# A change to a kernel

A Trainium2 kernel in raw Bass. Each change is traced through the code before it is run; then its result is given, and at the end why.

## The inputs

The reference program's inputs, by name, type and shape:

~~~text
x: float32 [8, 128, 512]
ctx_4096: float32 [8, 128, 512]
mask_BxSxS2_ff1: float32 [8, 128, 128]
L0_attn_Wq: float32 [512, 512]
L0_attn_bq: float32 [512]
L0_attn_Wk: float32 [512, 512]
L0_attn_bk: float32 [512]
L0_attn_Wv: float32 [512, 512]
L0_attn_bv: float32 [512]
L0_attn_Wo: float32 [512, 512]
L0_attn_bo: float32 [512]
L0_xattn_wq: float32 [512, 4096]
L0_xattn_wk: float32 [512, 1024]
L0_xattn_wv: float32 [512, 1024]
L0_xattn_wo: float32 [4096, 512]
L0_ffn_gate_qweight: int32 [64, 1376]
L0_ffn_gate_scales: float16 [4, 1376]
L0_ffn_gate_zeros: int32 [4, 172]
L0_ffn_up_qweight: int32 [64, 1376]
L0_ffn_up_scales: float16 [4, 1376]
L0_ffn_up_zeros: int32 [4, 172]
L0_ffn_down_qweight: int32 [172, 512]
L0_ffn_down_scales: float16 [11, 512]
L0_ffn_down_zeros: int32 [11, 64]
~~~

## The kernel

This version passes the check below. Parts that the changes do not touch are left out, as marked.

~~~python
from contextlib import ExitStack
import numpy as np
import concourse.bass as bass
from concourse import mybir
ALU = mybir.AluOpType
ACT = mybir.ActivationFunctionType
AX_X = mybir.AxisListType.X
F32 = mybir.dt.float32
F16 = mybir.dt.float16
BF16 = mybir.dt.bfloat16
I32 = mybir.dt.int32
U16 = mybir.dt.uint16
P = 128
NB, S, D = 8, 128, 512
T = NB * S
NK = D // P
HALF = 512
NHALF = T // HALF
BH = HALF // S
# ... lines 20 to 28 left out
E_X = 6
E_W = 8
E_QK = 6
# ... lines 32 to 42 left out
ORDER = ([(0, 0), (1, 0), (0, 1), (1, 1)] + [(g, h) for g in range(2, G - 2) for h in range(NHALF)]
         + [(G - 2, 0), (G - 1, 0), (G - 2, 1), (G - 1, 1)])
T0 = STEPS1 + 6
IDLE = 16
STEPS = len(ORDER) * BH
END = T0 + STEPS
def fill_plan():
    plan = [(STEPS1 - 12, "k", (0,)), (STEPS1 - 11, "o", (0,)), (STEPS1 - 10, "o", (1,)), (STEPS1 - 9, "t", (0, 0))]
    plan += [(STEPS1 - 9, "o", (2,)), (STEPS1 - 8, "t", (0, 1)), (STEPS1 - 8, "o", (3,)), (STEPS1 - 7, "t", (0, 2))]
    plan += [(STEPS1 - 7, "v", (0,)), (STEPS1 - 6, "t", (0, 3))]
    plan += [(STEPS1 - 5 + h, "q", (0, h)) for h in range(QH)]
# ... lines 54 to 60 stand in the diff
        plan += [(s, "q", (block, 0)), (s, "k", (block,)), (s + 1, "q", (block, 1)), (s + 2, "q", (block, 2)),
                 (s + 3, "q", (block, 3)), (s + 3 if block < len(ORDER) - 1 else s + 4, "v", (block,))]
    plan += [(END - 5, "t", (1, 0)), (END - 5, "t", (1, 1)), (END - 4, "t", (1, 2)), (END - 3, "t", (1, 3))]
    plan.sort(key=lambda fill: fill[0])
    return plan
FILLS = fill_plan()
NF = len(FILLS)
ROPES = [f for f, (_, kind, _) in enumerate(FILLS) if kind in "qk"]
BLOCK_OF = {(g, h): n for n, (g, h) in enumerate(ORDER)}
# ... lines 70 to 76 stand in the diff
    return sum(1 for r in ROPES if r < f)
def first_fill(g):
    return min(f for f, (_, kind, what) in enumerate(FILLS) if kind in "kvq" and ORDER[what[0]][0] == g)
def last_fill(g):
    return max(f for f, (_, kind, what) in enumerate(FILLS) if kind in "kvq" and ORDER[what[0]][0] == g)
def last_merge(g):
    return BH * BLOCK_OF[(g, NHALF - 1)] + BH - 1
def weight_plan():
    qkv = {0: [39, 41, 42, 43, 44, 45], 1: [54, 55, 56, 57, 58, 59]}
    out = {0: [50, 52, 60, 61], 1: [T0 + 2, T0 + 3, T0 + 4, T0 + 5]}
    for g in range(2, G):
        s, room = FILLS[last_fill(g - 2)][0] + 1, FILLS[first_fill(g)][0] - FILLS[last_fill(g - 2)][0] - 1
        qkv[g] = [s + p for p in range(6)] if room >= 6 else [s, s, s + 1, s + 1, s + 2, s + 2]
        s = T0 + last_merge(g - 2) + 4
        out[g] = [s + h for h in range(QH)]
    return qkv, out
QKV_SLOT, OUT_SLOT = weight_plan()
W1_SLOT = {(3, 0): 7, (3, 1): 9, (3, 2): 10}
X_SLOT = {0: 10, 1: 12, 2: 14, 3: 15}
CTX_SLOT = {(1, 0): 9, (1, 1): 11, (1, 2): 25, (1, 3): 29}
POOL_CTX_SLOT = {(0, 0): 25, (0, 1): 27, (0, 2): 29, (0, 3): 31}
WO1_SLOT = {0: 35, 1: 39, 2: 41, 3: 43}
TABLE_SLOT, MASK_SLOT, BIAS_SLOT, SCALES_SLOT = 18, 23, 17, 26
# ... lines 100 to 105 stand in the diff
GATE_UP = [(i, 0) for i in range(NSPLIT)] + CODED
WOVEN = [(i, 1) for i in range(NSPLIT)]
PER_WOVEN = 3
CODE_BANK = 0, 1, 6, 7, 0, 1, 2, 3
WOVEN_BANK = 4, 5
GU_POS = {ih: n for n, ih in enumerate(GATE_UP)}
FIRST_LATE = min(n for n, (_, h) in enumerate(GATE_UP) if h == 1)
def is_coded(n):
    return GATE_UP[n][0] >= NSPLIT
def coded_before(n):
# ... lines 116 to 120 left out
CODES_SLOT = {0: T0 + 20, 1: T0 + 48, 2: T0 + 49, 3: T0 + 53, 4: T0 + 62, 5: END + 4}
WEIGHTS_SLOT = {0: T0 + 22, 1: T0 + 50, 2: T0 + 56, 3: T0 + 61}
LOAD_CODES = {0: T0 + 4, 1: T0 + 6}
LOAD_CODES.update({i + 2: slot + 1 for i, slot in CODES_SLOT.items() if slot < T0 + 60})
# ... lines 125 to 127 left out
LAST_TILE = {b: max(v for v in range(STEPS) if ORDER[v // BH][1] * BH + v % BH == b) for b in range(NB)}
def decoder_kernel(nc, x, xT, ctxT, mask, wqT, wkT, wvT, woT, bq, bk, bv, bo, xwq, xwk, xwv, xwo,
                   fq, fs, fz, fc, stack_d, tables_d, ident_d, tri_d, cosq_d, sinq_d, cosk_d, sink_d, shq_d, shz_d, out):
    with ExitStack() as ctx:
        def sem(name):
            return ctx.enter_context(nc.semaphore(name))
        def sb(name, shape, dt, stack=ctx):
            return stack.enter_context(nc.sbuf_tensor(name, shape, dt))
        bank = [ctx.enter_context(nc.psum_tensor(f"bank{i}", [P, 512], F32)) for i in range(8)]
        res = sb("res", [P, NB, D], F32)
        aTh = sb("aTh", [P, NK, T], F16)
        aTl = sb("aTl", [P, NK, T], F16)
        prob = sb("prob", [P, 2, 512], F32)
        pT = sb("pT", [P, 2, 2, 512], F16)
        nmax = sb("nmax", [P, 2, 4], F32)
        ebias = sb("ebias", [P, 2, 4], F32)
        ident = sb("ident", [P, P], F32)
        identb = sb("identb", [P, P], BF16)
        tri = sb("tri", [P, P], BF16)
        mbias = sb("mbias", [P, NB, S], BF16)
        bcol = sb("bcol", [P, 3, NK], F32)
        bcols = sb("bcols", [P, 3, NK], F32)
        cosq = sb("cosq", [P, S], F32)
        sinq = sb("sinq", [P, S], F32)
        cosk = sb("cosk", [P, S], F32)
        sink = sb("sink", [P, S], F32)
        shq = sb("shq", [P, 1], U16)
        shz = sb("shz", [P, PACK], I32)
        rden1 = sb("rden1", [P, 2, HC], F32)
        den2 = sb("den2", [P, 2, QH], F32)
        rden2 = sb("rden2", [P, 2, QH], F32)
        dens = sb("dens", [P, 2, QH], F32)
        lnst, lnst2 = sb("lnst", [P, 2, 6], F32), sb("lnst2", [P, 2, 6], F32)
# ... lines 161 to 166 stand in the diff
            with ExitStack() as place:
                if kb:
                    sb(f"under_{name}", [P, int(kb * 512)], F16, place)
                return sb(name, shape, dt, place)
        qstk = at(0, "qstk", [P, 2, 4, HALF], F16)
        kstk = at(8, "kstk", [P, 2, 2, 4, HALF], F16)
        q1h, q1l = at(24, "q1h", [P, HALF], F16), at(25, "q1l", [P, HALF], F16)
        k1h, k1l = at(26, "k1h", [P, HALF], F16), at(27, "k1l", [P, HALF], F16)
        v1h = at(28, "v1h", [P, 2, BH, HC, HD1 + 1], F16)
        v1l = at(30.25, "v1l", [P, 2, BH, HC, HD1], F16)
# ... lines 177 to 185 left out
        mask_f = at(103.5, "mask_f", [P, NB, S], F32)
# ... lines 187 to 228 left out
        early_in, table_in, res_in, wo1_in, codes_tab_in = (
            sem("early_in"), sem("table_in"), sem("res_in"), sem("wo1_in"), sem("codes_tab_in"))
        w1_in, ctx_in, x_in = sem("w1_in"), [sem("ctx_in0"), sem("ctx_in1")], [sem(f"x_in{k}") for k in range(NK)]
        x_late, w1_first, bias_in = sem("x_late"), [sem(f"w1_first{i}") for i in range(6)], sem("bias_in")
        first_hi, first_lo, idle_zero, idle_done = sem("first_hi"), sem("first_lo"), sem("idle_zero"), sem("idle_done")
        xT_hi, xT_lo, cT_hi, cT_lo = sem("xT_hi"), sem("xT_lo"), sem("cT_hi"), sem("cT_lo")
        consts_ready, mask_ready, res_ready, zeroed, power_set = (
            sem("consts_ready"), sem("mask_ready"), sem("res_ready"), sem("zeroed"), sem("power_set"))
        scaled_bias, wo1_hi, wo1_ready = sem("scaled_bias"), sem("wo1_hi"), sem("wo1_ready")
        w1_hi, w1_lo = sem("w1_hi"), sem("w1_lo")
        piece_scaled, piece_hi = sem("piece_scaled"), sem("piece_hi")
        k1_psum, q1_psum, v1_psum = sem("k1_psum"), sem("q1_psum"), sem("v1_psum")
        k1_f32, q1_f32, v1_hi, v1_lo = sem("k1_f32"), sem("q1_f32"), sem("v1_hi"), sem("v1_lo")
        qk_hi, qk_lo = sem("qk_hi"), sem("qk_lo")
        k1_out, q1_out, stack_in = sem("k1_out"), sem("q1_out"), [sem("stack_in0"), sem("stack_in1")]
        s_psum, nmax_done, ebias_done, exp_done = sem("s_psum"), sem("nmax_done"), sem("ebias_done"), sem("exp_done")
        t_psum, pT_hi, pT_lo = sem("t_psum"), sem("pT_hi"), sem("pT_lo")
        pv_done, rden_done, onrm_done, oT_psum = sem("pv_done"), sem("rden_done"), sem("onrm_done"), sem("oT_psum")
# ... lines 247 to 252 stand in the diff
        fill_psum, fill_free, rope_rot, rope_hi, rope_lo = (
            sem("fill_psum"), sem("fill_free"), sem("rope_rot"), sem("rope_hi"), sem("rope_lo"))
        v2_hi = sem("v2_hi")
        c_seeded = sem("c_seeded")
        c_s, c_nmax, c_ebias, c_exp = sem("c_s"), sem("c_nmax"), sem("c_ebias"), sem("c_exp")
        c_dens, c_rden, c_pnrm, c_pn_hi, c_pn_lo = sem("c_dens"), sem("c_rden"), sem("c_pnrm"), sem("c_pn_hi"), sem("c_pn_lo")
        c_pT_in = [sem("c_pT_in0"), sem("c_pT_in1")]
        c_pv, c_o_hi, c_o_lo, c_wo, c_acc = sem("c_pv"), sem("c_o_hi"), sem("c_o_lo"), sem("c_wo"), sem("c_acc")
        tab_step, tab_ready, tab_out, codes_in = sem("tab_step"), sem("tab_ready"), sem("tab_out"), [sem("codes_in0"), sem("codes_in1")]
        f_nib, f_dif, f_deq, f_whi, f_wlo, f_dlo = (
            sem("f_nib"), sem("f_dif"), sem("f_deq"), sem("f_whi"), sem("f_wlo"), sem("f_dlo"))
        f_gate, f_up, f_gated, f_inter, f_ihi, f_ilo = (
            sem("f_gate"), sem("f_up"), sem("f_gated"), sem("f_inter"), sem("f_ihi"), sem("f_ilo"))
        f_dcode, scales_in, f_yc, f_part, f_pair, f_parts = (
            sem("f_dcode"), sem("scales_in"), sem("f_yc"), sem("f_part"), sem("f_pair"), sem("f_parts"))
        w_gate, w_up, w_gated, w_inter, w_ihi, w_ilo, f_dlo_late = (
            sem("w_gate"), sem("w_up"), sem("w_gated"), sem("w_inter"), sem("w_ihi"), sem("w_ilo"), sem("f_dlo_late"))
        f_code, scol_ready, f_cb, f_left, f_sum, f_total = (
            sem("f_code"), sem("scol_ready"), sem("f_cb"), sem("f_left"), sem("f_sum"), [sem("f_total0"), sem("f_total1")])
        f_y, f_y16, out_done = sem("f_y"), sem("f_y16"), sem("out_done")
        def split_products(pe, out_ap, ah, al, bh, bl, first, last):
            pe.matmul(out_ap, ah, bh, start=first, stop=False)
            pe.matmul(out_ap, ah, bl, start=False, stop=False)
            return pe.matmul(out_ap, al, bh, start=False, stop=last)
        def rope_out(f):
            _, kind, what = FILLS[f]
# ... lines 279 to 286 left out
        def proj_bank(j, which):
            return bank[(3 * j + "kqv".index(which)) % 2]
# ... lines 289 to 298 left out
        def _(sp):
# ... lines 300 to 303 left out
            def keep_rows(j, first, done, counted):
# ... lines 305 to 307 left out
                for i, src in enumerate((k1h, k1l) if first == 0 else (q1h, q1l)):
                    sp.dma_start(stack_d[j % 2, first + i], src[:, :]).then_inc(done, 16)
# ... lines 310 to 313 left out
            def bring_keys(j):
# ... lines 315 to 317 left out
                for slot, part in enumerate((0, 1, 0)):
                    for side in range(2):
                        rows = slice(slot * ROWS + side * HD1, slot * ROWS + (side + 1) * HD1)
# ... lines 321 to 323 left out
            def stack_rows(j):
# ... lines 325 to 330 left out
                for slot, part in enumerate((2, 2, 3)):
                    sp.dma_start(qstk[slot * ROWS:(slot + 1) * ROWS, j % 2, :, :],
# ... lines 333 to 344 left out
            def load_o(g):
                if g == 0:
                    sp.wait_ge(wo1_ready, NK)
                    sp.wait_ge(mask_ready, 1)
                    sp.wait_ge(res_ready, NB)
# ... lines 350 to 360 left out
            def load_codes(i):
                if i == 0:
                    sp.wait_ge(fill_free, find_fill("o", NB - 1) + 1)
                if 2 <= i < DOWN_CODES[0] + 2:
                    sp.wait_ge(f_deq, i - 1)
                if i - 2 in DOWN_CODES:
                    sp.wait_ge(f_dcode, DOWN_CODES.index(i - 2) + 1)
# ... lines 368 to 371 left out
                if i in DOWN_CODES:
                    sp.wait_ge(c_wo, STEPS)
# ... lines 374 to 402 left out
            sp.dma_start(res[:, :, :], x.rearrange("b t d -> t b d")).then_inc(res_in, 16)
# ... lines 404 to 426 left out
            for t in range(STEPS1 - 8, END + 1):
                if 1 <= t - T0:
                    turn_probabilities(t - T0 - 1)
# ... lines 430 to 436 left out
                for i, slot in LOAD_CODES.items():
                    if slot == t:
# ... lines 439 to 441 left out
            for b in range(NB - 1):
                sp.wait_ge(ln_out, 2 * NB + b + 1)
                sp.dma_start(out[b], res[:, b, :]).then_inc(out_done, 16)
            sp.wait_ge(ln_out, 3 * NB)
            sp.dma_start(out[NB - 1, :, 0:D // 2], res[:, NB - 1, 0:D // 2]).then_inc(out_done, 16)
            sp.wait_ge(out_done, 16 * (NB + 1))
        @block.gpsimd
        def _(pool):
# ... lines 450 to 467 left out
            def add_bias(b):
                if b == 0:
                    pool.wait_ge(res_in, 32)
                nc.gpsimd.tensor_tensor(res[:, b, :], res[:, b, :], bo_bc[:, :], ALU.add).then_inc(res_ready, 1)
            pieces_done = 0
            def split_piece(hi, lo, src, lo_done, e=E_W):
                nonlocal pieces_done
                pieces_done += 1
                nc.gpsimd.tensor_scalar(src, src, 2.0 ** e, None, ALU.mult).then_inc(piece_scaled, 1)
# ... lines 477 to 500 left out
            def pieces(t):
                for (half, k), slot in POOL_CTX_SLOT.items():
                    if slot == t:
                        ctx_piece(half, k)
                for (c, i), slot in W1_SLOT.items():
                    if slot == t:
# ... lines 507 to 521 left out
            def rotated_lo(f):
                r = ropes_before(f)
                hi, lo = rope_out(f)
                pool.wait_ge(rope_hi, r + 1)
                nc.gpsimd.tensor_tensor(lo, rot[:, r % 2, :], hi, ALU.subtract).then_inc(rope_lo, 1)
            def p_norm(v):
                pool.wait_ge(c_rden, v + 1)
                nc.gpsimd.tensor_tensor(prob[:, v % 2, :].rearrange("p (h k) -> p h k", h=QH),
                                        prob[:, v % 2, :].rearrange("p (h k) -> p h k", h=QH),
                                        rden2[:, v % 2, :].unsqueeze(2).to_broadcast([P, QH, S]),
                                        ALU.mult).then_inc(c_pnrm, 1)
# ... lines 533 to 535 left out
            def scale_codes(i):
# ... lines 537 to 545 left out
                nc.gpsimd.tensor_tensor(deq[:, i % 2, w], dif[:, i % 2, w], tst[:, i % 2, 1, w], ALU.mult).then_inc(f_deq, 1)
# ... lines 547 to 565 left out
                for p in range(pairs):
                    pool.wait_ge(f_part, len(DOWN_CODES) * b + 2 * p + 2)
                    nc.gpsimd.tensor_tensor(part[:, b % 2, 2 * p, :], part[:, b % 2, 2 * p, :], part[:, b % 2, 2 * p + 1, :],
                                            ALU.add).then_inc(f_pair, 1)
                pool.wait_ge(f_pair, pairs * (b + 1))
                nc.gpsimd.tensor_tensor(part[:, b % 2, 0, :], part[:, b % 2, 0, :], part[:, b % 2, 2, :], ALU.add).then_inc(f_parts, 1)
            def inverse_sd(e):
                pool.wait_ge(ln_aggr, e + 1)
                if e >= 3:
                    pool.wait_ge(ln_out, e - 2)
# ... lines 576 to 581 stand in the diff
                        inverse_sd(layer * NB + b)
            for t in range(FIRST, END + 7):
                j, n, v = t // TILES1, t % TILES1, t - T0
                if 0 < j + 2 < BLOCKS and n == 6:
                    split_keys(j + 2)
                if 0 < j + 1 < BLOCKS and n == 0:
                    split_queries(j + 1)
                inverse_sds(0, t - 1)
                pieces(t)
                if BIAS_SLOT <= t < BIAS_SLOT + NB:
                    add_bias(t - BIAS_SLOT)
# ... lines 593 to 604 stand in the diff
                    if f in ROPES:
                        rotation_sum(f)
                for i in CODES_SLOT:
                    if CODES_SLOT[i] == t:
                        if v < STEPS:
                            p_lo(v)
                        scale_codes(i)
                if t == SCALES_SLOT:
                    pool.wait_ge(table_in, 112)
                    nc.gpsimd.tensor_copy(scol[:, :, :, :].rearrange("p i m k -> p (i m k)"), scol16[:, :]).then_inc(scol_ready, 1)
# ... lines 615 to 630 left out
            for b in range(NB):
                if b + 1 < NB:
                    add_parts(b + 1)
                inverse_sd(2 * NB + b)
        @block.scalar
        def _(act):
            def split_hi(dst, src, e):
                return nc.scalar.activation(dst, src, ACT.Copy, scale=2.0 ** e)
# ... lines 639 to 644 left out
            def k1_out_f32(j):
# ... lines 646 to 651 left out
                column = dict(scale=2.0 ** (E_QK - E_X - E_W), bias=bcols[:, 1, j % NK:j % NK + 1])
                if j == 0:
                    nc.scalar.activation(k1h[:, :], proj_bank(j, "k")[:, :], ACT.Identity, **column).then_inc(first_hi, 1)
                nc.scalar.activation(qkf[:, 0, :], proj_bank(j, "k")[:, :], ACT.Identity, **column).then_inc(k1_f32, 1)
            def q1_out_f32(j):
# ... lines 657 to 661 left out
                column = dict(scale=2.0 ** (E_QK - E_X - E_W), bias=bcols[:, 0, j % NK:j % NK + 1])
                if j == 0:
                    nc.scalar.activation(q1h[:, :], proj_bank(j, "q")[:, :], ACT.Identity, **column).then_inc(first_hi, 1)
                nc.scalar.activation(qkf[:, 1, :], proj_bank(j, "q")[:, :], ACT.Identity, **column).then_inc(q1_f32, 1)
            def v1_out(j):
# ... lines 667 to 669 left out
                nc.scalar.activation(v1h[:, j % 2, :, :, 0:HD1],
                                     proj_bank(j, "v")[:, :].rearrange("p (b h d) -> p b h d", b=BH, h=HC),
                                     ACT.Copy, scale=2.0 ** (E_V1 - E_X - E_W)).then_inc(v1_hi, 1)
            def exps1(u):
# ... lines 674 to 680 left out
                for j in range(4):
                    last = nc.scalar.activation(prob[:, u % 2, j * S:(j + 1) * S],
                                                bank[2 + u % 2][:, j * S:(j + 1) * S], ACT.Exp,
                                                bias=ebias[:, u % 2, j:j + 1], scale=2.0 ** (-2 * E_QK) / 4)
# ... lines 685 to 715 left out
            def rotated_hi(f):
                r, n = ropes_before(f), FILLS[f][2][0]
# ... lines 718 to 722 left out
            def values_hi(f):
                n = FILLS[f][2][0]
# ... lines 725 to 729 left out
            def turned_hi(f):
                b = FILLS[f][2][1]
# ... lines 732 to 745 left out
            def rotations(fills):
                for f in fills:
                    if f in ROPES:
                        rotated_hi(f)
            def bank_splits(fills):
                for f in fills:
                    if FILLS[f][1] == "v":
                        values_hi(f)
                    if FILLS[f][1] == "t":
                        turned_hi(f)
# ... lines 756 to 762 left out
            def bring_first_queries():
                act.wait_ge(q1_out, 32)
                for slot, part in enumerate((2, 2, 3)):
                    act.dma_start(qstk[slot * ROWS:(slot + 1) * ROWS, 0, :, :],
                                  stack_d[0, part].rearrange("(p r) t -> r p t", r=ROWS)).then_inc(stack_in[0], 16)
            with nc.allow_non_contiguous_dma("bias columns"):
                for i, src in enumerate((bq, bk, bv)):
                    act.dma_start(bcol[:, i, :], src.rearrange("(c p) -> p c", p=P)).then_inc(bias_in, 16)
            w1_split_hi(0, 0)
            for k in range(NK):
                x_split_hi(0, k)
            w1_split_hi(0, 1)
            act.wait_ge(bias_in, 48)
            for i, e in enumerate((E_QK, E_QK, E_V1)):
                split_hi(bcols[:, i, :], bcol[:, i, :], e).then_inc(scaled_bias, 1)
# ... lines 778 to 784 stand in the diff
                if 0 <= t < STEPS1:
                    exps1(t)
                if t >= STEPS1 - 2 and t < STEPS1:
                    seed_mask(t - STEPS1 + 2)
                if 1 <= t <= STEPS1:
                    p1_hi(t - 1)
                if j + 2 < BLOCKS and n == 6:
                    k1_out_f32(j + 2)
                if t == FIRST + 3:
                    for i in range(3):
                        w1_split_hi(1, i)
                if j + 1 < BLOCKS and n == 0 and t >= -TILES1:
                    q1_out_f32(j + 1)
                if t == FIRST + 5:
                    keep_first_queries()
                if t == FIRST + TILES1:
                    bring_first_queries()
                if t in (0, 1, 2):
                    w1_split_hi(2, t)
                for k, slot in X_SLOT.items():
                    if slot == t:
# ... lines 806 to 811 stand in the diff
                    act.wait_ge(c_exp, v - 1)
                    act.wait_ge(c_pn_lo, v - 1)
                split_hi(ebias[:, v % 2, :], nmax[:, v % 2, :], -E_QK - E_Q2).then_inc(c_ebias, 1)
                act.wait_ge(c_ebias, v + 1)
                for j in range(QH):
                    last = nc.scalar.activation(prob[:, v % 2, j * S:(j + 1) * S],
                                                bank[2 + v % 2][:, j * S:(j + 1) * S], ACT.Exp,
                                                bias=ebias[:, v % 2, j:j + 1], scale=2.0 ** (-E_QK - E_Q2),
                                                accum_out=den2[:, v % 2, j:j + 1])
                last.then_inc(c_exp, 1)
                act.wait_ge(c_exp, v + 1)
# ... lines 823 to 833 left out
            def weights_hi(i):
# ... lines 835 to 837 left out
                if i == 3:
                    act.wait_ge(rope_lo, len(ROPES))
# ... lines 840 to 844 left out
            def leave_bank(n, m, k):
# ... lines 846 to 851 left out
                nc.scalar.activation(left[m][:, k, :], bank[CODE_BANK[4 * m + k]][:, :], ACT.Copy,
                                     scale=scol[:, i - NSPLIT, m, k:k + 1]).then_inc(f_left, 1)
            def gate_silu(n):
# ... lines 855 to 862 left out
                nc.scalar.activation(gated[:, n % 2, :], src[:, :], ACT.Silu, scale=2.0 ** e).then_inc(f_gated, 1)
            def woven_silu(j):
# ... lines 865 to 867 left out
                nc.scalar.activation(gated_w[:, :], bank[WOVEN_BANK[0]][:, :], ACT.Silu,
                                     scale=2.0 ** (-E_X - E_W)).then_inc(w_gated, 1)
            def woven_hi(j):
                i, half = WOVEN[j]
                act.wait_ge(w_inter, j + 1)
                nc.scalar.activation(inh[i][:, half * HALF:(half + 1) * HALF], gated_w[:, :], ACT.Copy).then_inc(w_ihi, 1)
            def inter_hi(n):
                i, half = GATE_UP[n]
                act.wait_ge(f_inter, n + 1)
                nc.scalar.activation(inh[i][:, half * HALF:(half + 1) * HALF], gated[:, n % 2, :],
                                     ACT.Copy).then_inc(f_ihi, 1)
            for t in range(T0, END + 7):
# ... lines 880 to 892 stand in the diff
                    o_hi(v - 2)
                bank_splits([f for f in fills_at(t)[:1] if FILLS[f][1] == "t" and f not in turned_first(t)])
                bank_splits(fills_at(t)[1:])
                if t in LATE_TURN:
                    late_turned_hi(LATE_TURN[t])
                for i in WEIGHTS_SLOT:
                    if WEIGHTS_SLOT[i] == t:
                        weights_hi(i)
                for n in GU_USE:
                    if GU_USE[n] == t:
                        gate_silu(n)
                        if n + 1 < len(GU_USE):
                            inter_hi(n)
            for n in range(len(GU_USE), len(GATE_UP)):
                i, half = GATE_UP[n]
                leave_bank(n, 0, 0)
# ... lines 909 to 920 left out
            act.wait_ge(ln_out, 3 * NB + 1)
            act.dma_start(out[NB - 1, :, D // 2:D], res[:, NB - 1, D // 2:D]).then_inc(out_done, 16)
        @block.vector
        def _(dve):
            def split_lo(dst, src, hi, e):
                return nc.vector.scalar_tensor_tensor(out=dst, in0=src, scalar=2.0 ** e, in1=hi,
                                                      op0=ALU.mult, op1=ALU.subtract)
# ... lines 928 to 930 left out
            def ctx_split(half, k):
                cols, pieces = slice(half * HALF, (half + 1) * HALF), list(CTX_SLOT).index((half, k)) + 1
                dve.wait_ge(ctx_in[half], 16)
                nc.vector.tensor_scalar(cTh[:, k, cols], xs[half][:, k, :], 2.0 ** E_X, None, ALU.mult).then_inc(cT_hi, 1)
                dve.wait_ge(cT_hi, pieces)
                split_lo(cTl[:, k, cols], xs[half][:, k, :], cTh[:, k, cols], E_X).then_inc(cT_lo, 1)
            def wo1_split(k):
                dve.wait_ge(wo1_in, 16)
                nc.vector.tensor_scalar(woTh[:, k, :], woTs[:, k, :], 2.0 ** E_W, None, ALU.mult).then_inc(wo1_hi, 1)
# ... lines 940 to 958 left out
            def normalise(w):
# ... lines 960 to 965 left out
                nc.vector.tensor_tensor(onrm[:, w % 2, :].rearrange("p (h d) -> p h d", h=HC), o[:, :, 0:HD1],
                                        rden1[:, w % 2, :].unsqueeze(2).to_broadcast([P, HC, HD1]),
                                        ALU.mult).then_inc(onrm_done, 1)
            def turned_out(j):
                c, half = j % NK, j // NK
                cols, bias = slice(half * HALF, (half + 1) * HALF), bcols[:, 2, c:c + 1]
                dve.wait_ge(oT_psum, (j + 1) * BH)
                nc.vector.tensor_scalar(oTh[:, c, cols], bank[6][:, :], bias, None, ALU.add).then_inc(oT_hi, 1)
                dve.wait_ge(oT_hi, j + 1)
                nc.vector.scalar_tensor_tensor(out=oTl[:, c, cols], in0=bank[6][:, :], scalar=bias, in1=oTh[:, c, cols],
                                               op0=ALU.add, op1=ALU.subtract).then_inc(oT_lo, 1)
            def statistics(layer, b):
                e = layer * NB + b
                if layer == 0:
                    dve.wait_ge(fill_free, find_fill("o", b) + 1)
                elif layer == 1:
                    dve.wait_ge(c_acc, LAST_TILE[b] + 1)
                else:
# ... lines 984 to 989 stand in the diff
                dve.wait_ge(ln_rs, e + 1)
                nc.vector.tensor_scalar(r, r, lnmv[:, e % 3, 0:1], lnrs[:, e % 3, :], ALU.subtract,
                                        ALU.mult).then_inc(ln_out, 1)
            def add_self(f):
                b = FILLS[f][2][0]
                dve.wait_ge(fill_psum, f + 1)
                dve.wait_ge(res_ready, b + 1)
                nc.vector.scalar_tensor_tensor(out=res[:, b, :], in0=bank[f % 2][:, :], scalar=2.0 ** (-E_V1 - E_W),
                                               in1=res[:, b, :], op0=ALU.mult, op1=ALU.add).then_inc(fill_free, 1)
            def turned_lo(f):
                layer, b = FILLS[f][2]
                dve.wait_ge(xt_hi, sum(1 for k in FILLS[:f + 1] if k[1] == "t"))
# ... lines 1002 to 1011 left out
            def rotation_parts(f):
                r = ropes_before(f)
                cos, sin, e = (cosk, sink, E_QK) if FILLS[f][1] == "k" else (cosq, sinq, E_Q2)
# ... lines 1015 to 1018 left out
                for dst, src, to, table in ((rcos, every, every, cos), (rsin, hi, lo, sin), (rsin, lo, hi, sin)):
                    last = nc.vector.scalar_tensor_tensor(
                        out=as_batches(dst[to, r % 2, :]), in0=as_batches(bank[f % 2][src, :]), scalar=2.0 ** (e - E_X - E_W),
                        in1=by_batch(table, src), op0=ALU.mult, op1=ALU.mult)
                last.then_inc(fill_free, 1)
            def values_lo(f):
                n = FILLS[f][2][0]
# ... lines 1026 to 1028 left out
            def consume(f):
                kind = FILLS[f][1]
                if kind in "kq":
                    rotation_parts(f)
                if kind == "v":
                    values_lo(f)
                if kind == "t":
                    turned_lo(f)
                if kind == "o":
                    add_self(f)
                    statistics(0, FILLS[f][2][0])
# ... lines 1040 to 1045 left out
            def o_weight_lo(g, h):
                dve.wait_ge(xo_hi, QH * (g - len(POOL_OUT)) + h + 1)
                split_lo(xol[:, g % 2, h, :], xos[:, h, :], xoh[:, g % 2, h, :], E_W).then_inc(xo_lo, 1)
            def weight_pieces(t):
                for g in range(len(POOL_QKV), G):
                    for piece in range(6):
                        if QKV_SLOT[g][piece] == t:
                            qkv_lo(g, piece)
                for g in range(len(POOL_OUT), G):
                    for h in range(QH):
                        if OUT_SLOT[g][h] == t:
# ... lines 1057 to 1063 stand in the diff
                if v >= 2:
                    dve.wait_ge(c_exp, v - 1)
                nc.vector.tensor_reduce(nmax[:, v % 2, :], bank[2 + v % 2][:, :].rearrange("p (h k) -> p h k", h=QH),
                                        AX_X, ALU.max, negate=True).then_inc(c_nmax, 1)
            def row_sum_inverse(v):
                dve.wait_ge(c_dens, v + 1)
                nc.vector.reciprocal(rden2[:, v % 2, :], dens[:, v % 2, :]).then_inc(c_rden, 1)
            def o_lo(v):
                dve.wait_ge(c_o_hi, v + 1)
                if v >= 2:
# ... lines 1074 to 1076 left out
            def add_out(v):
                r = res[:, batch_of(v), :]
                dve.wait_ge(c_wo, v + 1)
                if v < BH:
                    dve.wait_ge(ln_out, batch_of(v) + 1)
                nc.vector.scalar_tensor_tensor(out=r, in0=bank[6 + v % 2][:, :], scalar=2.0 ** (-E_V2 - E_W),
                                               in1=r, op0=ALU.mult, op1=ALU.add).then_inc(c_acc, 1)
# ... lines 1084 to 1089 left out
            def table_scales():
                nc.vector.tensor_scalar(sw[:, :], ts[:, :], 2.0 ** E_W, None, ALU.mult).then_inc(tab_ready, 1)
# ... lines 1092 to 1123 left out
            def add_bank(n, m, k):
# ... lines 1125 to 1130 left out
                nc.vector.scalar_tensor_tensor(out=total[m][:, :], in0=bank[CODE_BANK[banks]][:, :],
                                               scalar=scol[:, i - NSPLIT, m, k:k + 1],
                                               in1=(left[m][:, 0, :] if k == 2 else total[m][:, :]),
                                               op0=ALU.mult, op1=ALU.add).then_inc(f_total[m], 1)
            def gate_times_up(n):
# ... lines 1136 to 1142 left out
                nc.vector.scalar_tensor_tensor(out=gated[:, n % 2, :], in0=up[:, :], scalar=2.0 ** e, in1=gated[:, n % 2, :],
                                               op0=ALU.mult, op1=ALU.mult).then_inc(f_inter, 1)
# ... lines 1145 to 1161 left out
            for t in range(FIRST, T0):
# ... lines 1163 to 1174 left out
                for f in turned_first(t):
                    consume(f)
# ... lines 1177 to 1185 left out
                for k, slot in X_SLOT.items():
                    if slot == t - 1:
                        x_split_lo(1, k)
                for (half, k), slot in CTX_SLOT.items():
                    if slot == t:
                        ctx_split(half, k)
                for k, slot in WO1_SLOT.items():
                    if slot == t:
# ... lines 1194 to 1197 left out
                if t == MASK_SLOT:
                    dve.wait_ge(table_in, 112)
                    nc.vector.tensor_scalar(mbias[:, :, :], mask_f[:, :, :], 0.0, NEG, ALU.is_equal,
                                            ALU.mult).then_inc(mask_ready, 1)
                weight_pieces(t - 1)
                for f in fills_at(t):
                    if f not in turned_first(t):
                        consume(f)
            for t in range(T0, END + 7):
                v = t - T0
                if 4 <= v < STEPS + 4:
                    add_out(v - 4)
                if v < STEPS:
                    row_max(v)
                if 4 <= v < STEPS + 4 and LAST_TILE[batch_of(v - 4)] == v - 4:
# ... lines 1213 to 1219 stand in the diff
                    row_sum_inverse(v)
                for f in fills_at(t)[:1]:
                    if f not in early:
                        consume(f)
# ... lines 1224 to 1230 stand in the diff
                    if WEIGHTS_SLOT.get(i) == t:
                        weights_lo(i)
                    if CODES_SLOT[i] == t:
                        digits(i)
                        differences(i)
                for n in GU_USE:
                    if GU_USE[n] == t:
                        gate_times_up(n)
            def finish(n):
                add_bank(n, 1, 2)
                add_bank(n, 1, 3)
                gate_times_up(n)
            def woven_times_up(j):
                dve.wait_ge(w_up, j + 1)
                dve.wait_ge(w_gated, j + 1)
                nc.vector.scalar_tensor_tensor(out=gated_w[:, :], in0=bank[WOVEN_BANK[1]][:, :], scalar=2.0 ** (E_I - E_X - E_W),
                                               in1=gated_w[:, :], op0=ALU.mult, op1=ALU.mult).then_inc(w_inter, 1)
# ... lines 1248 to 1260 left out
            def scale_part(b, e):
# ... lines 1262 to 1265 left out
                nc.vector.scalar_tensor_tensor(out=part[:, b % 2, e, :], in0=part_bank(use)[:, :], scalar=2.0 ** (-E_I - E_W),
                                               in1=wds[DOWN_CODES[e]][:, :], op0=ALU.mult, op1=ALU.mult).then_inc(f_part, 1)
            def add_ffn(b):
                dve.wait_ge(f_y, b + 1)
                dve.wait_ge(f_parts, b + 1)
                nc.vector.scalar_tensor_tensor(out=yh[:, b % 2, :], in0=bank[WOVEN_BANK[b % 2]][:, :], scalar=2.0 ** (-E_I - E_W),
                                               in1=part[:, b % 2, 0, :], op0=ALU.mult, op1=ALU.add).then_inc(f_y16, 1)
                dve.wait_ge(f_y16, b + 1)
                nc.vector.tensor_tensor(res[:, b, :], res[:, b, :], yh[:, b % 2, :], ALU.add).then_inc(ln_sum, 1)
# ... lines 1275 to 1277 left out
            def add_ffn_half(b, m):
# ... lines 1279 to 1282 left out
                nc.vector.scalar_tensor_tensor(out=yh[:, b % 2, cols], in0=last_bank(m)[:, cols], scalar=2.0 ** (-E_I - E_W),
                                               in1=part[:, b % 2, 0, cols], op0=ALU.mult, op1=ALU.add).then_inc(f_y16, 1)
                dve.wait_ge(f_y16, b + 1 + m)
                nc.vector.tensor_tensor(res[:, b, cols], res[:, b, cols], yh[:, b % 2, cols], ALU.add).then_inc(ln_sum, 1)
                dve.wait_ge(ln_sum, b + 1 + m)
                nc.vector.bn_stats(lnst2[:, m, :], res[:, b, cols]).then_inc(ln_stat, 1)
            def normalised_half(b, m):
                e, r = 2 * NB + b, res[:, b, m * D // 2:(m + 1) * D // 2]
                dve.wait_ge(ln_rs, e + 1)
                nc.vector.tensor_scalar(r, r, lnmv[:, e % 3, 0:1], lnrs[:, e % 3, :], ALU.subtract,
                                        ALU.mult).then_inc(ln_out, 1)
            for b in range(NB - 1):
                add_ffn(b)
                statistics(2, b)
                if b + 2 < NB:
                    for e in range(len(DOWN_CODES)):
                        scale_part(b + 2, e)
                if b == NB - 2:
                    add_ffn_half(NB - 1, 0)
                normalised(2, b)
            e = 3 * NB - 1
            add_ffn_half(NB - 1, 1)
            dve.wait_ge(ln_stat, e + 2)
            nc.vector.bn_aggr(lnmv[:, e % 3, :], lnst2[:, :, :].rearrange("p m s -> p (m s)")).then_inc(ln_aggr, 1)
            for m in range(2):
                normalised_half(NB - 1, m)
        @block.tensor
        def _(pe):
# ... lines 1311 to 1320 left out
            def project_part(dst, wh, wl, cols, part, first=False):
                for k in (2 * part, 2 * part + 1):
                    if first:
# ... lines 1324 to 1327 left out
            def keys1(j, part):
# ... lines 1329 to 1335 left out
                last = project_part(proj_bank(j, "k")[:, :], w1h[c][:, 0, :, :], w1l[c][:, 0, :, :], cols, part,
                                    first=(j == 0))
# ... lines 1338 to 1402 left out
            def fill(f):
                _, kind, what = FILLS[f]
# ... lines 1405 to 1438 left out
                else:
                    layer, b = what
                    pe.wait_ge(ln_out, layer * NB + b + 1)
                    for k in range(NK):
                        last = pe_.transpose(dst[:, k * P:(k + 1) * P], res[:, b, k * P:(k + 1) * P], ident[:, :])
                last.then_inc(fill_psum, 1)
            def late_turn(b):
                pe.wait_ge(ln_out, NB + b + 1)
                if b >= BH + 2:
                    pe.wait_ge(late_lo, b - BH - 1)
                elif b == BH:
                    pe.wait_ge(c_o_lo, STEPS - 1)
                else:
                    pe.wait_ge(c_o_lo, STEPS)
                for k in range(NK):
                    last = pe_.transpose(bank[4 + b % 2][:, k * P:(k + 1) * P], res[:, b, k * P:(k + 1) * P], ident[:, :])
                last.then_inc(late_psum, 1)
            def scores(v):
                n = v // BH
                t = slice(v % BH * S, (v % BH + 1) * S)
                if v % BH == 0:
                    pe.wait_ge(rope_lo, 1 + max(ropes_before(f) for f in ROPES if FILLS[f][2][0] == n))
# ... lines 1461 to 1494 left out
            def gate_or_up(n, m):
                i, half = GATE_UP[n]
                if m == 0:
# ... lines 1498 to 1500 left out
                    if n == 1:
                        pe.wait_ge(c_exp, STEPS)
# ... lines 1503 to 1507 left out
            def bank_free(c, p):
# ... lines 1509 to 1515 left out
                elif m == 0:
                    pe.wait_ge(c_acc, STEPS)
# ... lines 1518 to 1565 left out
            def down(b):
# ... lines 1567 to 1574 left out
                for k in DOWN_SPLIT:
                    if k == DOWN_SPLIT[3] and b == 0:
                        down_codes(0)
                    if k == DOWN_SPLIT[5 if b == 0 else 3] and b + 1 < NB:
# ... lines 1579 to 1582 left out
            def down_last():
                b = NB - 1
# ... lines 1585 to 1597 left out
            for t in range(FIRST, T0):
# ... lines 1599 to 1607 left out
                for f in fills_at(t)[:1]:
                    fill(f)
                if 3 <= t <= STEPS1 + 2:
                    weigh1(t - 3)
                if 1 <= t <= STEPS1:
                    turn1(t - 1)
                if 6 <= t <= STEPS1 + 4 and t % 2 == 0:
                    turn_out1((t - 6) // 2)
                for f in fills_at(t)[1:]:
                    fill(f)
            for t in range(T0, END + 7):
# ... lines 1619 to 1637 stand in the diff
                if t in LATE_TURN:
                    late_turn(LATE_TURN[t])
                if t in EARLY_GU:
                    if v != STEPS + 2:
                        gate_or_up(EARLY_GU[t], 0)
                    gate_or_up(EARLY_GU[t], 1)
            for n in range(len(GU_USE), len(GATE_UP)):
                coded_gate_up(n)
            for b in range(NB - 1):
                down(b)
# ... lines 1648 to 1697 left out
def kernel(**inputs):
# ... lines 1699 to 1710 left out
    out = nc.dram_tensor("out", (NB, S, D), F32, kind="ExternalOutput").ap()
    decoder_kernel(nc, *args, out)
    return run_bass_kernel_spmd(nc, [arrays], core_ids=[0]).results[0]["out"]
~~~

## The check

Each version is built for the chip and then run in the instruction-level simulator with its race detector on. The run must end, and the outputs must be finite and agree with the reference within bounds. A version can fail by a data race, a semaphore race, a deadlock, NaN or inf, wrong values, a read of memory that it has not written, or a refusal by the build. The simulator fills memory that was never written with NaN and refuses most reads of bytes that still belong to an earlier tile. The race detector takes semaphore waits and drains, with what follows from them, as order. Queue order serves between TensorE's matmuls and transposes, except in the row-tile case below; on another engine it does not order a compute instruction's write after an earlier compute instruction's read, whatever the distance. It also counts as data races, when nothing orders them, two engines on one PSUM bank and 32-partition quadrant, reads included; two matmuls from different row tiles of one tiling mode into one bank and quadrant; and two Pool instructions in which different Q7 cores both read or both write the same 16 partitions, the cores being counted from each operand's start partition. A wait on an engine's compute instruction covers its earlier compute instructions. Most reads of SBUF or PSUM bytes last written under another tensor's name are refused, padding included.

## Change 1, to the kernel above

~~~diff
--- before.py
+++ after.py
@@ -54,7 +54,7 @@
     plan += [(STEPS1 - 1, "k", (1,)), (STEPS1, "v", (1,))]
     plan += [(STEPS1 + 1, "q", (1, 0)), (STEPS1 + 2, "q", (1, 1)), (STEPS1 + 3, "q", (1, 2)), (STEPS1 + 5, "q", (1, 3))]
     plan += [(T0, "o", (4,)), (T0, "o", (5,)), (T0 + 1, "o", (6,)), (T0 + 1, "o", (7,))]
-    plan += [(T0 + 2, "k", (2,)), (T0 + 2, "t", (0, 4)), (T0 + 2, "t", (0, 5)), (T0 + 3, "t", (0, 6)), (T0 + 3, "t", (0, 7))]
+    plan += [(T0 + 2, "t", (0, 4)), (T0 + 2, "t", (0, 5)), (T0 + 2, "k", (2,)), (T0 + 3, "t", (0, 6)), (T0 + 3, "t", (0, 7))]
     plan += [(T0 + 4, "q", (2, 0)), (T0 + 4, "q", (2, 1)), (T0 + 5, "q", (2, 2)), (T0 + 6, "q", (2, 3)), (T0 + 6, "v", (2,))]
     for block in range(3, len(ORDER)):
         s = T0 + BH * (block - 1) - 1
@@ -70,7 +70,7 @@
 def fills_at(t):
     return [f for f, fill in enumerate(FILLS) if fill[0] == t]
 def turned_first(t):
-    return [f for f in fills_at(t)[:1] if FILLS[f][1] == "t"]
+    return [f for f in fills_at(t)[:2 if t == T0 + 2 else 1] if FILLS[f][1] == "t"]
 def find_fill(kind, *what):
     return FILLS.index(next(f for f in FILLS if f[1] == kind and f[2] == what))
 def ropes_before(f):
@@ -100,6 +100,7 @@
 POOL_QKV, POOL_OUT = (0, 1), (0,)
 APPLY_SLOT = {(0, b): FILLS[find_fill("o", b)][0] + 1 for b in range(NB)}
 APPLY_SLOT.update({(1, b): T0 + BH * (BLOCK_OF[(G - 1, b // BH)]) + b % BH + 5 for b in range(NB)})
+SHIFTED = [(0, b) for b in range(BH, NB)]
 LATE_TURN = {APPLY_SLOT[(1, b)] + 1: b for b in range(BH, NB)}
 NSPLIT = 4
 CODED = [(i, h) for i in range(NSPLIT, NI) for h in range(NHALF)]
@@ -161,6 +162,7 @@
         lnmv = sb("lnmv", [P, 3, 2], F32)
         lnve, lnrs = sb("lnve", [P, 3, 1], F32), sb("lnrs", [P, 3, 1], F32)
         power = sb("power", [P, 1], F32)
+        lnsh = sb("lnsh", [P, BH, 1], F32)
         scol16 = sb("scol16", [P, (NI - NSPLIT) * 2 * NK], F16)
         scol = sb("scol", [P, NI - NSPLIT, 2, NK], F32)
         def at(kb, name, shape, dt):
@@ -247,6 +249,7 @@
         oT_hi, oT_lo = sem("oT_hi"), sem("oT_lo")
         ln_sum, ln_stat, ln_aggr, ln_ve, ln_rs, ln_out = (
             sem("ln_sum"), sem("ln_stat"), sem("ln_aggr"), sem("ln_ve"), sem("ln_rs"), sem("ln_out"))
+        ln_shift = sem("ln_shift")
         xt_hi, late_psum, late_hi, late_lo = sem("xt_hi"), sem("late_psum"), sem("late_hi"), sem("late_lo")
         xq_in, xkv_in, xo_in = sem("xq_in"), sem("xkv_in"), sem("xo_in")
         xq_hi, xq_lo, xo_hi, xo_lo = sem("xq_hi"), sem("xq_lo"), sem("xo_hi"), sem("xo_lo")
@@ -576,6 +579,10 @@
                 nc.gpsimd.tensor_scalar(lnve[:, e % 3, :], lnmv[:, e % 3, 1:2], EPS, None, ALU.add).then_inc(ln_ve, 1)
                 pool.wait_ge(ln_ve, e + 1)
                 nc.gpsimd.tensor_tensor(lnrs[:, e % 3, :], lnve[:, e % 3, :], power[:, :], ALU.pow).then_inc(ln_rs, 1)
+                if divmod(e, NB) in SHIFTED:
+                    pool.wait_ge(ln_rs, e + 1)
+                    nc.gpsimd.tensor_scalar(lnsh[:, SHIFTED.index(divmod(e, NB)), :], lnmv[:, e % 3, 0:1], lnrs[:, e % 3, :], -1.0,
+                                            ALU.mult, ALU.mult).then_inc(ln_shift, 1)
             def inverse_sds(layer, t):
                 for (norm, b), slot in APPLY_SLOT.items():
                     if norm == layer and slot == t + 1:
@@ -593,12 +600,17 @@
                 if 1 <= v <= STEPS and t - 1 not in CODES_SLOT.values():
                     p_lo(v - 1)
                 inverse_sds(1, t)
-                for f in fills_at(t - 1)[:1]:
-                    if f in ROPES:
-                        rotated_lo(f)
+                if t < T0:
+                    for f in fills_at(t - 2):
+                        if f in ROPES:
+                            rotated_lo(f)
+                if v >= 1:
+                    for f in fills_at(t - 1)[:1]:
+                        if f in ROPES:
+                            rotated_lo(f)
                 if 0 <= v < STEPS:
                     p_norm(v)
-                for f in fills_at(t - 1)[1:]:
+                for f in fills_at(t - 1)[1 if v >= 1 else 0:] if v >= 0 else []:
                     if f in ROPES:
                         rotated_lo(f)
                 for f in fills_at(t):
@@ -778,7 +790,6 @@
             w1_split_hi(0, 2)
             for t in range(FIRST, T0):
                 j, n = t // TILES1, t % TILES1
-                rotations(fills_at(t - 1))
                 if j + 1 < BLOCKS and n == 4 and t > -TILES1:
                     v1_out(j + 1)
                 bank_splits(turned_first(t))
@@ -806,6 +817,12 @@
                         x_split_hi(1, k)
                 weight_pieces(t)
                 bank_splits([f for f in fills_at(t) if f not in turned_first(t)])
+                rotations(fills_at(t - 1))
+            def scaled_norm(layer, b):
+                e, r = layer * NB + b, res[:, b, :]
+                act.wait_ge(ln_shift, SHIFTED.index((layer, b)) + 1)
+                nc.scalar.activation(r, r, ACT.Identity, scale=lnrs[:, e % 3, :],
+                                     bias=lnsh[:, SHIFTED.index((layer, b)), :]).then_inc(ln_out, 1)
             def exps(v):
                 act.wait_ge(c_nmax, v + 1)
                 if v >= 2:
@@ -880,13 +897,19 @@
                 v = t - T0
                 if 1 <= v <= STEPS:
                     p_hi(v - 1)
-                rotations(fills_at(t - 1)[:1])
+                if v >= 1:
+                    rotations(fills_at(t - 1)[:1])
                 bank_splits(turned_first(t))
+                shifted = [(layer, b) for layer, b in SHIFTED if APPLY_SLOT[(layer, b)] == t]
+                for layer, b in shifted[:1]:
+                    scaled_norm(layer, b)
                 if v < STEPS:
                     exps(v)
+                for layer, b in shifted[1:]:
+                    scaled_norm(layer, b)
                 if v + 2 < STEPS:
                     seed_mask(v + 2)
-                rotations(fills_at(t - 1)[1:])
+                rotations(fills_at(t - 1)[1 if v >= 1 else 0:])
                 weight_pieces(t)
                 bank_splits([f for f in fills_at(t)[:1] if FILLS[f][1] == "v"])
                 if 2 <= v <= STEPS + 1:
@@ -984,6 +1007,8 @@
                     dve.wait_ge(ln_sum, b + 1)
                 nc.vector.bn_stats(lnst[:, e % 2, :], res[:, b, :]).then_inc(ln_stat, 1)
                 dve.wait_ge(ln_stat, e + 1)
+                if divmod(e - 3, NB) in SHIFTED:
+                    dve.wait_ge(ln_shift, SHIFTED.index(divmod(e - 3, NB)) + 1)
                 nc.vector.bn_aggr(lnmv[:, e % 3, :], lnst[:, e % 2, :]).then_inc(ln_aggr, 1)
             def normalised(layer, b):
                 e, r = layer * NB + b, res[:, b, :]
@@ -1057,7 +1082,7 @@
                             o_weight_lo(g, h)
             def apply_norms(t):
                 for (layer, b), slot in APPLY_SLOT.items():
-                    if slot == t:
+                    if slot == t and (layer, b) not in SHIFTED:
                         normalised(layer, b)
             def row_max(v):
                 dve.wait_ge(c_s, v + 1)
@@ -1213,7 +1238,7 @@
                     statistics(1, batch_of(v - 4))
                 weight_pieces(t - 1)
                 apply_norms(t)
-                early = [f for f in fills_at(t)[:1] if f in ROPES] + turned_first(t)
+                early = [f for f in fills_at(t)[:1] if f in ROPES] + turned_first(t) + [f for f in fills_at(t) if FILLS[f][1] == "o"]
                 for f in early:
                     consume(f)
                 if v < STEPS:
@@ -1224,7 +1249,8 @@
                 if 2 <= v <= STEPS + 1:
                     o_lo(v - 2)
                 for f in fills_at(t)[1:]:
-                    consume(f)
+                    if f not in early:
+                        consume(f)
                 if t in LATE_TURN:
                     late_turned_lo(LATE_TURN[t])
                 for i in CODES_SLOT:
@@ -1619,19 +1645,20 @@
                 v = t - T0
                 if v < STEPS:
                     scores(v)
-                for f in fills_at(t)[:1]:
+                first = max(1, len(turned_first(t)))
+                for f in fills_at(t)[:first]:
                     fill(f)
-                if v == STEPS + 1:
+                if v in (3, STEPS + 1):
                     merge(v - 3)
                 if v == STEPS + 2:
                     gate_or_up(EARLY_GU[t], 0)
                 if 2 <= v <= STEPS + 1:
                     weigh(v - 2)
-                rest = fills_at(t)[1:]
+                rest = fills_at(t)[first:]
                 behind = rest[1:] if v >= 3 and len(rest) == 2 else []
                 for f in rest[:len(rest) - len(behind)]:
                     fill(f)
-                if 3 <= v <= STEPS + 2 and v != STEPS + 1:
+                if 3 < v <= STEPS + 2 and v != STEPS + 1:
                     merge(v - 3)
                 for f in behind:
                     fill(f)
~~~

### Trace

1. The hunks, in order.
- Plan: at T0+2 the order becomes t(0,4), t(0,5), k(2). The bank of fill f is `f % 2`.
- `turned_first`: takes two fills at T0+2, one elsewhere.
- New: `SHIFTED` = (0,4)..(0,7), `lnsh` [P,4,1] F32 and semaphore `ln_shift`.
- Pool `inverse_sd`: one more op, mean × rs × -1, into `lnsh`.
- Pool: `rotated_lo` lags by two slots before T0, and the T0 edge changes.
- ACT before T0: `rotations` moves to the slot's end.
- ACT: new `scaled_norm` writes `res` and raises `ln_out`.
- ACT from T0: `rotations` changes at v = 0, and `scaled_norm` goes around `exps`.
- DVE `statistics`: waits on `ln_shift` for e-3 in SHIFTED. `apply_norms` skips SHIFTED.
- DVE: `early` gains the "o" fills, and `fills_at(t)[1:]` is filtered by `early`.
- PE: `first` = 2 at T0+2, and `merge(0)` at v = 3 moves before `weigh(1)`.

2. New operands. `lnsh` adds 16 bytes per partition. The Pool op takes F32 SBUF inputs, a [P,1] scalar and an immediate. ACTIVATE computes func(scale·in + bias), and per-partition pointers for both are allowed by the Trainium skill's ScalarE page. The value r·rs - mean·rs equals (r - mean)·rs. Before reading `lnrs`, Pool executes `pool.wait_ge(ln_rs, e + 1)`. Operands and value are sound.

3. Does `ln_out`, now raised by two engines, stay ordered? DVE gives 1..4. ACT gives 5 after `ln_shift` 1, which follows `ln_rs` 5 and `ln_aggr` 5; that DVE instruction comes after normalised(0,3). ACT gives 5..8 in its own order. DVE's ninth follows `c_acc` at `LAST_TILE[0]+1`, hence half-1 work by PE after its transposes waited for `ln_out` 8. The increments form a single chain.

4. Ring reuse of depth 3. Pool at e = 7 overwrites `lnrs[1]`, which ACT read for e = 4; it waits for `ln_out` ≥ 5. At e = 10 it waits for 8. `bn_aggr` at e = 7 overwrites `lnmv[1]` after `ln_shift` ≥ 1, and e = 8, 9, 10 wait for 2, 3, 4. For `lnst[0]` at e = 6, the earlier reader is `bn_aggr`(4). DVE's `wait_ge(ln_stat, 6)` in statistics(0,5) is met by an instruction issued after that reader and covers it. No hole here.

5. Deadlock at T0+1? statistics(0,7) on DVE waits for `ln_shift` 1. Pool issues inverse_sd(4) at the head of slot T0+1, after p_norm(0), whose `c_rden` 1 comes from DVE's T0. Pool needs `ln_aggr` 5, also from DVE's T0. ACT's scaled_norm(0,4) comes before exps(1), and exps(1) needs `c_nmax` 2 from row_max(1), issued before `early`. Pool's inverse_sd(7) at T0+2 needs `ln_out` 5 from ACT's T0+1. No cycle shows.

6. Rope edge. Pool at T0-1 handles fills of T0-3, q(1,2). Slot T0-2 = STEPS1+4 has no fill. At T0 the slice `[1 if v >= 1 else 0:]` handles q(1,3) of slot T0-1. ACT rotates q(1,3) at T0 after exps(0). At T0+3, k(2) is element 2 of its slot, so the `[1:]` loops take it on both engines. Each rope fill is handled once. The waits inside `rotation_sum` are not printed.

7. PE at T0+2: scores(2), t4, t5, weigh(0), k2. Let t4 = f. Then t5 = f+1, k2 = f+2 and t6 = f+3, so t5 and t6 share a bank. DVE at T0+2: `early` = turned_first = [t4, t5], then `[1:]` = [t5, k2], where `if f not in early` drops t5. PE and DVE each handle t5 once.

8. ACT at T0+2, the same count. `bank_splits(turned_first(t))` runs turned_hi(t4) and turned_hi(t5). Then scaled_norm(0,6), exps(2), scaled_norm(0,7), seed_mask(4), weights and o_hi(0). The `[:1]` line excludes t4 through `f not in turned_first(t)`. The next printed line, which the diff leaves alone, is `bank_splits(fills_at(t)[1:])`, with `fills_at(T0+2)[1:]` = [t5, k2]. `bank_splits` is printed whole around its test `if FILLS[f][1] == "t": turned_hi(f)` and has no filter. Thus turned_hi(t5) is issued twice. Before the change k2 came first, `turned_first` was empty and t4, t5 ran only from `[1:]`.

9. Does the duplicate hurt? The middle of turned_hi is left out, but its role is fixed by the users: it splits the transposed bank into the hi part and raises `xt_hi`, which `turned_lo` awaits. The first copy lets DVE's turned_lo(t5) run in `early`, reading both the same PSUM bank and the hi part just written. The second copy reads that bank and rewrites that hi part.

10. Is the second copy ordered after DVE's turned_lo(t5)? Printed ACT waits in between: `ln_shift` 3 and 4, from DVE's T0+1 work; `c_nmax` 3, from row_max(2), ahead of `early`; `c_exp` and `c_pn_lo` at 1; ACT's own `c_ebias` and `c_exp` at 3. o_hi(0) evidently needs weigh(0), which PE issues before k2, the first fill of that slot that needs t4's bank freed. DVE's first later signal that ACT consumes is `c_rden` 3, through p_norm(2) and p_hi(2) at T0+3. Nothing printed orders the pair, so it is a PSUM bank conflict by ACT and DVE and an SBUF write against a read. The Trainium skill's PSUM page says that two engines on one bank and quadrant collide, reads included.

11. Further effects. PE's t6 at T0+3 overwrites t5's bank once DVE frees it, with nothing holding it for ACT's second read. `xt_hi` also runs one ahead: turned_lo(t6) can be released by the duplicate instead of t6's own hi split and read unwritten or stale hi data. The increments all come from ACT in queue order, so this too shows as a data race.

12. `merge(0)` before `weigh(1)` at v = 3: DVE's o_lo(0) is issued in T0+2, so it is available. This closes without a cycle.

13. Weighing. The norm transfer to ACT holds, with chained `ln_out` and guarded rings. The certain fault is the second turned_hi(t5) at T0+2, left by an ACT line that did not follow the widened `turned_first`. It blocks nothing, since its `fill_psum` count is already reached, so a hang is unlikely. The forecast is a data race reported around t5's bank or its hi half, ahead of any value difference.

Verdict before the run: it fails with a data race (chance of passing: 5 in 100).

### Result

The version failed with a data race.

~~~text
PsumBankConflict: PSUM bank conflict (core 0): Activation READ(bank1) and the earlier DVE READ(bank1) both use PSUM bank 1, partitions 0-31, and nothing orders them: the earlier instruction is DVE instruction #330 and engine Activation is only synchronized with DVE instructions through #328.
Prior Instruction I-5379 : DVE TensorScalarPtr wait:S[xt_hi]>=6 out=[dt.float16@aTl_set+640:[[4096, 128], [1024, 4], [1, 128]]] in=[dt.float32@bank1_set:[[512, 128], [1, 512]], 64, dt.float16@aTh_set+640:[[4096, 128], [1024, 4], [1, 128]]] op0=AluOpType.mult reverse0=False op1=AluOpType.subtract reverse1=False apply_transpose=False is_tensor_scalar_addr=False is_scalar_tensor_tensor=True is_tensor_tensor_scan=False negate_second_output=False  update:S[fill_free]++1
Current Instruction I-2723 : ACT Activation wait:S[fill_psum]>=26 out=[dt.float16@aTh_set+640:[[4096, 128], [1024, 4], [1, 128]]] in=[dt.float32@bank1_set:[[512, 128], [1, 512]], 0, 64, 0] func=ActivationFunctionType.Copy  update:S[xt_hi]++1
~~~

## Trying a fix

Steps 8 to 10 found this fault. `fill_psum`>=26 names fill 25, t(0,5), in bank1; the ACT read is its second turned_hi. The DVE read, #330, is its turned_lo, waiting for `xt_hi`>=6, while Activation is synchronized only through #328. A repair can filter ACT's `[1:]` by `turned_first`.

~~~diff
--- before.py
+++ after.py
@@ -916,5 +916,5 @@
                     o_hi(v - 2)
                 bank_splits([f for f in fills_at(t)[:1] if FILLS[f][1] == "t" and f not in turned_first(t)])
-                bank_splits(fills_at(t)[1:])
+                bank_splits([f for f in fills_at(t)[1:] if f not in turned_first(t)])
                 if t in LATE_TURN:
                     late_turned_hi(LATE_TURN[t])
~~~

ACT then splits t(0,5) once, ahead of DVE's turned_lo, and `xt_hi` again counts one per transpose. In other slots `turned_first` holds at most the first fill, so the new filter drops nothing there. DVE already filters by `early`, and PE by `first`. The remaining risk is a later fault hidden so far: the lagged `rotated_lo`, the earlier `merge(0)`, or a wait in a left-out line. The printed orders show none, so a pass is likely. Chance of passing: 83 in 100.

The patched version passed the check.

The patched version passed the check, so ACT's second split at T0+2 was the only fault the check reported; it was not run on a chip. The patch cures it: it removes the duplicated call of `turned_hi` and adds no wait. The filter is not the only repair: a slice that starts after `turned_first`, as PE uses, would leave out t(0,5) as well. It gives up no part of the change and no overlap, and the printed loops of PE, DVE and Pool show no other place to mend. The lag of `rotated_lo` and the earlier `merge(0)` passed only together with the rest.

## Why change 1 failed

The race detector's rule decides: two engines on one bank and quadrant, reads included, need an order. Before the change `turned_first` took only from `fills_at(t)[:1]`, so it could never meet `[1:]`. The Trainium skill's PSUM page measures ScalarE-read against VectorE-read on one bank and quadrant as an error in which the colliding readers mostly get wrong data, so a chip would be harmed if the reads overlap (not run).

The trace in hindsight. The verdict before the run was right. Step 8 decided it, by running ACT's T0+2 slot line by line, and step 10 found the missing order against DVE's `turned_lo`; both hold. Step 10's "evidently needs weigh(0)" is a guess at the left-out `o_hi`, and step 9 infers the left-out body of `turned_hi`. The message settles the latter: it reads bank 1, writes `aTh` and increments `xt_hi`. Step 11's count fits the code, as fill 27 is the seventh turn fill and the duplicate supplies a seventh increment; that it "too shows as a data race" was not run. The patched version lacks the extra increment. Its pass also settles for the simulator the doubts of steps 3 to 6 and 12.

To carry over. When a helper that selects fills for early handling is widened to more elements, check on every engine each later loop over the same slot for a filter or a slice that leaves out the elements already handled; here PE and DVE followed and one ACT line did not.
